# A change to a kernel

A Trainium2 kernel in raw Bass. Each change is traced through the code before it is run; then its result is given, and at the end why.

## The inputs

From the reference program:

~~~python
kernel_name = 'mk_lm_tower_d2_tok_ids256_r4_230e69'
~~~

The reference program's inputs, by name, type and shape:

~~~text
x: int32 [2, 1024]
L0_tok_W: float32 [50257, 64]
L0_attn_Wq: float32 [64, 64]
L0_attn_Wkv: float32 [128, 64]
L0_attn_Wproj: float32 [64, 64]
L0_attn_bproj: float32 [64]
L0_ffn_ln1_w: float32 [64]
L0_ffn_ln2_w: float32 [64]
L0_ffn_wq: float32 [64, 64]
L0_ffn_wk: float32 [32, 64]
L0_ffn_wv: float32 [32, 64]
L0_ffn_wo: float32 [64, 64]
L0_ffn_router_w: float32 [8, 64]
L0_ffn_w1: float32 [8, 170, 64]
L0_ffn_w2: float32 [8, 64, 170]
L0_ffn_w3: float32 [8, 170, 64]
L1_attn_u_w: float32 [192, 64]
L1_attn_u_b: float32 [192]
L1_attn_v_w: float32 [192, 64]
L1_attn_v_b: float32 [192]
L1_attn_o_w: float32 [64, 192]
L1_attn_o_b: float32 [64]
L1_attn_t_w: float32 [64, 64]
L1_attn_t_b: float32 [64]
L1_attn_pos_w: float32 [8, 1]
L1_attn_pos_b: float32 [8]
L1_attn_rpe_lw: float32 [3, 8, 8]
L1_attn_rpe_lb: float32 [3, 8]
L1_attn_out_w: float32 [192, 8]
L1_attn_out_b: float32 [192]
L1_ffn_weight: float32 [64, 64]
L1_ffn_bias: float32 [64]
~~~

## The kernel

This version passes the check below. Parts that the changes do not touch are left out, as marked.

~~~python
from contextlib import ExitStack
import numpy as np
import concourse.bass as bass
from concourse import mybir
F32 = mybir.dt.float32
F32R = mybir.dt.float32r
BF16 = mybir.dt.bfloat16
I32 = mybir.dt.int32
ALU = mybir.AluOpType
ACT = mybir.ActivationFunctionType
AXX = mybir.AxisListType.X
P = 128
B, N, C = 2, 1024, 64
NT = N // P
H1 = 8
NH, NKV, HD = 4, 2, 16
NE, HID = 8, 170
# ... lines 18 to 22 left out
L = N // 2
NB = N // L
NW = 3
WINDOW = {(0, 0): 0, (0, 1): 1, (1, 0): 2, (1, 1): 0}
NU = L // 2 // P
NM = L // P
NK = L // P
CONSTANTS = {n: i + 1 for i, n in enumerate(("geo_zero", "geo_ones", "va1_ones", "va2_zero", "va2_ones", "wst_zero",
# ... lines 31 to 36 left out
TERMS_Q = [0, 0, 0, 1, 1, 2]
TERMS_K = [0, 1, 2, 0, 1, 0]
MROW = 16 * len(TERMS_Q)
KROWS = MROW + 3
TOPK_OFF = float(NE)
LAG = 4
GSLOTS = LAG + 1
ALL_PAIRS = 4 * NPAIR
DOWNS = {(n, n3): [] for n in range(ALL_PAIRS) for n3 in range(3)}
for _n in range(LAG, ALL_PAIRS):
    if _n < 2 * LAG:
        DOWNS[_n, 1] += [m for m in (2 * (_n - LAG) - 1,) if m >= 0]
        DOWNS[_n, 2] += [2 * (_n - LAG)]
# ... lines 50 to 67 stand in the diff
               ("wo2", P), ("v3", 2 * D1), ("u3", 2 * D1), ("o3", 3 * P), ("t3", P), ("w4", P),
               ("bproj", P), ("ub", 2 * D1), ("vb", 2 * D1), ("ob", P), ("tb", P), ("b4", P), ("ln2", P),
               ("ln1", 1), ("mask_c", P), ("mask_k", 16), ("eidx", P), ("enum", P)):
    WCOLS[_n] = (_at, _at + _w)
    _at += _w
WTOT = _at
RCOLS = {}
_at = 0
for _n, _w in (("lag", 2 * P), ("ones", P), ("l0", P), ("l1", P), ("l2", P), ("pw", 1), ("pb", 1), ("b0", 1), ("b1", 1),
               ("b2", 1), ("outw", NW * D1), ("alt", NM * 2)):
# ... lines 78 to 87 left out
def spread(v, dim, n):
    v = v.unsqueeze(dim)
    shape = list(v.shape)
    shape[dim] = n
    return v.broadcast_to(shape)
def build(nc, idx, emb, pe, wpack, rpack, epack, ident, bfc, rope, tm, tu, tk, scr_q, scr_k, out):
    with ExitStack() as ctx:
        def sb(name, shape, dt=F32):
            return ctx.enter_context(nc.sbuf_tensor(name, shape, dt))
        def sem(name):
            return ctx.enter_context(nc.semaphore(name))
        ps = ctx.enter_context(nc.psum_tensor("ps", [P, 8, 512], F32))
        idx_s = sb("idx_s", [P, NT * B], I32)
        w = sb("w", [P, WTOT])
        rp = sb("rp", [P, RTOT])
        ew = sb("ew", [P, ETOT - NSPLIT])
        idt = sb("idt", [P, P])
        bfc_s = sb("bfc_s", [P, 3 * P + B * NPAIR * P], BF16)
        arena = sb("arena", [P, 2 * NT * N])
        tu_s = sb("tu_s", [P, 2, NU, L])
        tk_s = sb("tk_s", [P, 2, NK, L // 2])
        h = sb("h", [P, NT, B, C])
        xc = sb("xc", [P, NT, B, C])
        sq = sb("sq", [P, NT, B, C])
        x1 = sb("x1", [P, NT, B, C])
        xT = sb("xT", [P, N])
        st = sb("st", [P, 12, NT * B])
        rw = sb("rw", [P, 8, NT * B * NE])
        def W(name, lo=0, hi=None):
            a, b = WCOLS[name]
            return w[:, a + lo:(b if hi is None else a + hi)]
# ... lines 119 to 121 left out
        def E(name, lo=0, hi=None):
            a, b = ECOLS[name]
            return ew[:, a - NSPLIT + lo:(b if hi is None else a + hi) - NSPLIT]
        def EP(piece, name, lo, hi):
            a = ECOLS[name][0]
            return piece[:, a + lo:a + hi]
        mask_ts, mask_st, ident_b = bfc_s[:, 0:P], bfc_s[:, P:2 * P], bfc_s[:, 2 * P:3 * P]
# ... lines 129 to 131 left out
        def plan(region, *parts):
            at, views = 0, []
            for shape, dt in parts:
                cols = int(np.prod(shape)) // (2 if dt == BF16 else 1)
                v = region[:, at:at + cols]
                at += cols
                v = v if dt == F32 else v.bitcast(dt)
                names = ["a", "b", "c", "d"][:len(shape)]
                if len(shape) > 1:
                    v = v.rearrange("p (%s) -> p %s" % (" ".join(names), " ".join(names)),
                                    **dict(zip(names[1:], shape[1:])))
# ... lines 143 to 152 stand in the diff
        zacc = (xc[:].rearrange("p j b c -> p (j b c)"), sq[:].rearrange("p j b c -> p (j b c)"))
        us, vs, osp, prd = plan(arena, ([NT, 384], F32), ([NT, 384], F32), ([NB * NK, 2, 384], F32), ([4, 2, 384], F32))
        _, yT3 = plan(arena, ([NT, 384], F32), ([NT, 3, P], F32))
        gt2 = sb("gt2", [P, P])
        af = sb("af", [P, NK, 2, NW, D1])
        afx = sb("afx", [P, 2, NW, D1])
# ... lines 159 to 166 stand in the diff
        with ExitStack() as experts:
            e_hi, e_lo, xs = (experts.enter_context(nc.sbuf_tensor(n, sh, F32R)) for n, sh in (
                ("e_hi", [P, NSPLIT]), ("e_lo", [P, NSPLIT]), ("xs", [P, B, N])))
        share = sb("share", [P, 2 * NSPLIT + B * N])
        pe_s, va1, kf1, qf1, qr, kr_, gt, rh, geo = plan(
            share, ([NT, C], F32), ([NT, 132], F32), ([NT, B, C], F32), ([N], F32), ([N], F32), ([N], F32),
            ([2, L], F32), ([4, 2 * P], F32), ([2, NM, 32], F32))
        kr = kr_[0:64]
        veo, y3, ssum = plan(share, ([2, NB, NU, 384], F32), ([2, 384], F32), ([2 * NB, 2, 384], F32))
# ... lines 176 to 180 left out
        def S(name):
            if name not in names:
                names[name] = sem(name)
            return names[name]
        def mm(o, l, r, start=True, stop=True, **kw):
            return nc.tensor.matmul(o, l, r, start=start, stop=stop, **kw)
        block = ctx.enter_context(nc.Block())
        @block.sync
        def _(sp):
            sp.dma_start(idx_s[:], idx).then_inc(ld_idx, 16)
            sp.dma_start(rp[:], rpack).then_inc(ld_rp, 16)
            sp.dma_start(idt[:], ident).then_inc(ld_id, 16)
            sp.dma_start(pe_s[:], pe).then_inc(ld_pe, 16)
            sp.dma_start(w[:], wpack).then_inc(ld_w, 16)
            sp.dma_start(rope_s[:], rope).then_inc(ld_rope, 16)
            sp.dma_start(bfc_s[:], bfc).then_inc(ld_bf, 16)
            sp.wait_ge(gathered[0], 8 * NT * B)
            sp.wait_ge(gathered[1], 8 * NT * B)
            for s in range(2):
                sp.dma_start(tm_s[:, s], tm[s]).then_inc(ld_m, 16)
            sp.dma_start(ew[:], epack[:, NSPLIT:ETOT]).then_inc(ld_e, 16)
# ... lines 202 to 228 stand in the diff
                             sq[:, 4 * a:4 * a + 4].rearrange("p j b c -> p (j b c)")).then_inc(S("stored"), 16)
            sp.wait_ge(S("stored"), 32)
        @block.gpsimd
        def _(pool):
            def step(ins):
                chain[0] += 1
                ins.then_inc(pool_chain, 1)
                pool.wait_ge(pool_chain, chain[0])
# ... lines 237 to 248 left out
            nc.gpsimd.memset(va2[:], 0.0).then_inc(S("constants"), 1)
            pool.wait_ge(S("constants"), CONSTANTS["va2_zero"])
            nc.gpsimd.memset(va2[:, :, :, :, HD:HD + 1], 1.0).then_inc(S("constants"), 1)
# ... lines 252 to 255 left out
            nc.gpsimd.memset(kst[MROW:KROWS], 1.0).then_inc(S("constants"), 1)
# ... lines 257 to 268 left out
            nc.gpsimd.tensor_tensor(veo[:, 1, 1], vs[:, 4:6], vs[:, 6:8], ALU.subtract).then_inc(S("odd"), 1)
            for n in range(NB * NK):
                kt, i = n // NB, n % NB
                for o in range(NB):
                    q = NB * n + o
                    pool.wait_ge(S("prd"), q + 1)
                    if i == 0:
                        dst = osp[:, o * NK + kt]
                    else:
                        dst = ssum[:, (kt % 2) * NB + o]
# ... lines 279 to 281 left out
                    nc.gpsimd.tensor_tensor(dst[:, 0], p1[:, 0], p1[:, 1], ALU.subtract).then_inc(S("part"), 1)
                    nc.gpsimd.tensor_tensor(dst[:, 1], p2[:, 0], p2[:, 1], ALU.add).then_inc(S("part"), 1)
        @block.tensor
        def _(pe):
            def transposes(src, banks, ready, done, values=(1, 2)):
                for j in range(NT):
                    if j % 4 == 0:
                        pe.wait_ge(ready, values[j // 4])
                    ins = nc.tensor.transpose(ps[:, banks + j // 4, (j % 4) * P:(j % 4 + 1) * P],
                                              src[:, j].rearrange("p b c -> p (b c)"), idt[:])
                    if j % 4 == 3:
                        ins.then_inc(done, 1)
# ... lines 294 to 305 left out
            for i in range(LAYERS + 1):
                pe.wait_ge(S("r_sq"), i + 1)
                mm(ps[:, 0, 0:2 * P], RP("ones"), rh[:, 1]).then_inc(S("r_ss"), 1)
                if i < LAYERS:
                    pe.wait_ge(S("r_act"), i + 1)
                    mm(ps[:, 1, 0:2 * P], RP("l%d" % i), rh[:, 3]).then_inc(S("r_lin"), 1)
# ... lines 312 to 316 left out
            for c in range(2):
                pe.wait_ge(S(("xT1_lo", "xT1_hi")[c]), 1)
                mm(ps[:, 4 + c], W("q1"), xT[:, c * 512:(c + 1) * 512]).then_inc(S("q1"), 1)
            pe.wait_ge(S("r_act"), LAYERS + 1)
            nc.tensor.transpose(ps[:, 7, 0:P], rh[:, 3, 0:P], idt[:])
            nc.tensor.transpose(ps[:, 7, P:2 * P], rh[:, 3, P:2 * P], idt[:]).then_inc(S("r_T"), 1)
            KVB = (0, 1, 2, 3)
            for j in range(NT):
                mm(ps[:, KVB[j // 2], (j % 2) * 256:(j % 2 + 1) * 256], xT[:, j * P:(j + 1) * P], W("kv1")).then_inc(S("kv1"), 1)
            keep_warm(6, 6)
            pe.wait_ge(S("constants"), CONSTANTS["va1_ones"])
            for j in range(NT):
# ... lines 329 to 331 left out
                ins = mm(ps[:, 6, 0:P + 1], kf1[:, j].rearrange("p b c -> p (b c)"), va1[:, j, 0:P + 1],
# ... lines 333 to 336 left out
            for j in range(NT):
                ins = mm(ps[:, j // 2, (j % 2) * 256:(j % 2) * 256 + 144], qf1[:, j * P:(j + 1) * P], cbd[:])
# ... lines 339 to 341 left out
            transposes(sq, 4, S("attn1"), S("T1b"))
# ... lines 343 to 345 left out
            for s in range(2):
                for q in range(NM):
                    ins = mm(ps[32 * q:32 * q + 32, 4 + s], geo[:, s, q, :], tm_s[:, s, q, :], tile_position=(0, 32 * q))
                ins.then_inc(S("gf"), 1)
            for q in range(NM):
                a = RCOLS["alt"][0] + 2 * q
                ins = mm(ps[32 * q:32 * q + 32, 6, 0:2], geo[:, 0, q, :], rp[:, a:a + 2], tile_position=(0, 32 * q))
            ins.then_inc(S("gf"), 1)
            pe.wait_ge(S("gt_done"), 4)
            def transfer(n, bank):
                lhs = gt2[:] if n == 2 * NK else gt[:, 1 - n % 2, n // 2 * P:(n // 2 + 1) * P]
                for x in range(2):
                    ins = mm(ps[:, bank + x, 0:288], lhs, RP("outw")[:, x * 288:(x + 1) * 288])
# ... lines 359 to 364 left out
            transposes(sq, 2, S("n2"), S("T2"))
            for name, bank, rows in (("q2", 4, P), ("q2r", 6, P), ("k2", 0, 64), ("k2r", 2, 64)):
                for c in range(2):
                    if name == "q2":
                        pe.wait_ge(S(("xT2_lo", "xT2_hi")[c]), 1)
                    ins = mm(ps[0:rows, bank + c], W(name), xT[:, c * 512:(c + 1) * 512])
                ins.then_inc(S("qk2"), 1)
            pe.wait_ge(S("qrot"), 1)
            for j in range(NT):
                ins = mm(ps[:, 4, j * 64:(j + 1) * 64], xT[:, j * P:(j + 1) * P], W("v2"))
            ins.then_inc(S("v2"), 1)
            pe.wait_ge(S("krot"), 1)
            for n in range(EARLY_AF, 2 * NK + 1):
                transfer(n, 2 * (n - EARLY_AF))
            pe.wait_ge(S("stacks0"), 12 * 16)
# ... lines 380 to 469 stand in the diff
                pe.wait_ge(S("fhl"), 2 * half + 2)
                for b in range(B):
                    bank = (0, 4)[b] + half
                    for j in range(4 * half, 4 * half + 4):
                        ins = nc.tensor.transpose(ps[:, bank, (j % 4) * P:(j % 4 + 1) * P],
                                                  fhl[:, j, b].rearrange("p q c -> p (q c)"), idt[:])
                    ins.then_inc(S("Te"), 1)
            pe.wait_ge(S("e_split"), 2)
            pe.wait_ge(S("xs_lo"), B)
            for b in range(B):
                pe.wait_ge(S("xs_hi"), b + 1)
                for j in range(NT):
                    o = ps[:, 6, (j * B + b) * 8:(j * B + b + 1) * 8]
                    mm(o, xs[:, b, j * P:(j + 1) * P], EP(e_hi, "rt", 0, 8), start=True, stop=False)
                    ins = mm(o, xs[:, b, j * P:(j + 1) * P], EP(e_lo, "rt", 0, 8), start=False, stop=True)
# ... lines 485 to 487 left out
            def up(t, pr, n3):
# ... lines 489 to 495 left out
                for m, name in enumerate(("w1", "w3")):
                    o = ps[:, 2 * (n % 3) + m]
                    mm(o, EP(e_hi, name, tile * P, (tile + 1) * P), rhs, start=True, stop=False)
                    ins = mm(o, EP(e_lo, name, tile * P, (tile + 1) * P), rhs, start=False, stop=True)
                ins.then_inc(S("up"), 1)
            def down(t, pr):
# ... lines 502 to 507 left out
                mm(ps[:, 7], selw(b, pr), wst[:, hf * 512:(hf + 1) * 512]).then_inc(S("wbp"), 1)
                pe.wait_ge(S("gated"), 3 * (n + 1))
                o = ps[:, 6]
                for k in range(2):
                    e = 2 * pr + k
                    mm(o[64 * k:64 * k + 64], E("w2m", e * 64, (e + 1) * 64), gh[:, n % GSLOTS, k, :], start=True, stop=False,
                       tile_position=(0, 64 * k), skip_group_check=True)
                mm(o, E("w2r", pr * P, (pr + 1) * P), gh[:, n % GSLOTS, 2, :], start=False, stop=True,
                   skip_group_check=True).then_inc(S("down"), 1)
            def experts_out(t):
# ... lines 518 to 521 left out
                for j in range(4 * hf, 4 * hf + 4):
                    ins = mm(ps[:, hf, (j % 4) * P + b * 64:(j % 4) * P + b * 64 + 64], zacc[b][:, j * P:(j + 1) * P], E("ii"))
# ... lines 524 to 542 left out
            def uv(n):
                tile = n % NT
                at = (tile // 4) * L + (1 - tile // 2 % 2) * (L // 2) + tile % 2 * P
                bank = 4 + n % 4 if n < NT else tile
                mm(ps[:, bank, 0:384], xT[:, at:at + P], W(("v3", "u3")[n // NT])).then_inc(S("uv"), 1)
# ... lines 548 to 617 left out
        def _(act):
            chain = [0]
            def step(ins):
                chain[0] += 1
                ins.then_inc(act_chain, 1)
                act.wait_ge(act_chain, chain[0])
            def evac(bank, done_wait, value, out_sem, scale=None):
                act.wait_ge(done_wait, value)
                if scale is None:
                    nc.scalar.copy(xT[:, 0:512], ps[:, bank]).then_inc(out_sem, 1)
                else:
                    nc.scalar.activation(xT[:, 0:512], ps[:, bank], ACT.Copy, scale=scale).then_inc(out_sem, 1)
            def squares(i, src):
                for a in range(2):
                    act.wait_ge(S("centred"), 2 * i + a + 1)
                    nc.scalar.activation(sq[:, 4 * a:4 * a + 4], src[:, 4 * a:4 * a + 4], ACT.Square).then_inc(S("squared"), 1)
# ... lines 634 to 640 left out
            nc.scalar.activation(rh[:, 0], RP("lag"), ACT.Identity, scale=RP("pw"), bias=RP("pb")).then_inc(S("r_h"), 1)
            for i in range(LAYERS):
# ... lines 643 to 645 left out
                nc.scalar.activation(rh[:, 2], ps[:, 0, 0:2 * P], ACT.Sqrt, scale=1.0 / R).then_inc(S("r_rms"), 1)
# ... lines 647 to 652 left out
            nc.scalar.activation(rh[:, 2], ps[:, 0, 0:2 * P], ACT.Sqrt, scale=1.0 / R).then_inc(S("r_rms"), 1)
            evac(2, S("T1"), 1, S("xT1_lo"))
            next_function(ACT.Exp)
            act.wait_ge(S("qmin"), 1)
            nc.scalar.activation(qf1[:], tmp[:], ACT.Exp).then_inc(S("qexp"), 1)
            for a in range(2):
                act.wait_ge(S("kmin"), a + 1)
                nc.scalar.activation(kf1[:, 4 * a:4 * a + 4], kf1[:, 4 * a:4 * a + 4], ACT.Exp).then_inc(S("kexp"), 1)
            for a in range(2):
                act.wait_ge(S("kf1"), a + 1)
                nc.scalar.copy(va1[:, 4 * a:4 * a + 4, 0:P].rearrange("p j (b c) -> p j b c", b=B),
# ... lines 664 to 666 left out
            for s in range(2):
                act.wait_ge(S("gf"), s + 1)
                nc.scalar.copy(gt[:, s], ps[:, 4 + s]).then_inc(S("gt_done"), 1)
            nc.scalar.copy(gt2[:, 1:P], ps[:, 4, 1:P]).then_inc(S("gt_done"), 1)
            act.wait_ge(S("gf"), 3)
            nc.scalar.copy(gt2[:, 0:1], ps[:, 6, 0:1]).then_inc(S("gt_done"), 1)
            def af_copy(n, bank):
                act.wait_ge(S("afp"), n + 1)
                dst = afx[:, 1] if n == 2 * NK else af[:, n // 2, n % 2]
                nc.scalar.copy(dst.rearrange("p d c -> p (d c)").rearrange("p (x c) -> p x c", x=2),
                               ps[:, bank:bank + 2, 0:288]).then_inc(S("af_done"), 1)
# ... lines 678 to 686 left out
            next_function(ACT.Exp)
            evac(2, S("T2"), 1, S("xT2_lo"), scale=W("ln1"))
            act.wait_ge(S("gf"), 3)
            act.wait_ge(S("qrot"), 2)
            nc.scalar.copy(pieces_q[:, 0], qr[:]).then_inc(S("rounded"), 1)
            act.wait_ge(S("qrot"), 3)
            nc.scalar.copy(pieces_k[0:64, 0], kr[:]).then_inc(S("rounded"), 1)
            act.wait_ge(S("rest"), 1)
            nc.scalar.copy(pieces_q[:, 1], tmp[:]).then_inc(S("rounded"), 1)
            act.wait_ge(S("rest"), 2)
            nc.scalar.copy(pieces_k[0:64, 1], qf1[0:64]).then_inc(S("rounded"), 1)
            act.wait_ge(S("v2"), 1)
            act.wait_ge(S("constants"), CONSTANTS["va2_ones"])
            nc.scalar.copy(va2[:, :, :, :, 0:HD],
                           ps[:, 4].rearrange("p (j b k d) -> p j b k d", j=NT, b=B, k=NKV)).then_inc(S("va2"), 1)
            for n in range(EARLY_AF, 2 * NK + 1):
# ... lines 703 to 725 stand in the diff
            act.wait_ge(S("mean_squares"), NORMS["var2b"])
            nc.scalar.activation(st[:, 3], st[:, 2], ACT.Sqrt).then_inc(S("roots"), 1)
            next_function(ACT.Exp)
            for b in range(B):
                act.wait_ge(S("Te"), b + 1)
                nc.scalar.copy(xs[:, b, 0:512], ps[:, (0, 4)[b]]).then_inc(S("xs_lo"), 1)
            act.wait_ge(S("lmax"), 1)
            nc.scalar.activation(rw[:, 1], rw[:, 0], ACT.Exp).then_inc(S("lexp"), 1)
            next_function(ACT.Silu)
            for n in range(ALL_PAIRS):
                for n3 in range(3):
# ... lines 737 to 741 left out
                    for d in DOWNS[n, n3]:
# ... lines 743 to 745 left out
                        nc.scalar.copy(wb[:, d % 2], ps[:, 7]).then_inc(S("wb"), 1)
                if n == LAG - 1:
                    act.wait_ge(S("wT"), 1)
                    act.wait_ge(S("constants"), CONSTANTS["wst_zero"])
                    nc.scalar.copy(wst[0:96], ps[0:96, 6:8].rearrange("p a t -> p (a t)")).then_inc(S("wst"), 1)
# ... lines 751 to 756 left out
            nc.scalar.copy(xT[:, 0:L // 2], ps[:, 2, 0:L // 2][:, ::-1]).then_inc(S("xT3_lo"), 1)
            nc.scalar.copy(xT[:, L // 2:L], ps[:, 2, L // 2:L]).then_inc(S("xT3_lo"), 1)
            def y_columns(n):
                act.wait_ge(S("yTp"), n + 1)
                src = ps[:, 4 + n % 2, 0:384].rearrange("p (c t) -> p c t", c=3)
                nc.scalar.copy(yT3[:, n], src[:, :, ::-1] if n % 2 else src).then_inc(S("yT3"), 1)
            for n in range(2 * NT):
                act.wait_ge(S("uv_read"), n + 1)
                dst = (vs if n < NT else us)[:, n % NT]
                nc.scalar.activation(dst, dst, ACT.Silu).then_inc(S("uv_silu"), 1)
            next_function(ACT.Sqrt)
            for unit in range(NB * NU):
# ... lines 769 to 771 left out
                nc.scalar.copy(tmp[:, 0:384], ps[:, 2 * (unit % 2), 0:384]).then_inc(S("inv_even"), 1)
# ... lines 773 to 780 left out
            nc.scalar.activation(st[:, 3], st[:, 2], ACT.Sqrt, scale=1.0 / D1).then_inc(S("roots"), 1)
# ... lines 782 to 792 left out
        def _(dve):
            V = nc.vector
            chain = [0]
            def step(ins):
                chain[0] += 1
                ins.then_inc(dve_chain, 1)
                dve.wait_ge(dve_chain, chain[0])
            def evac(bank, done_wait, value, out_sem, scale=None):
                dve.wait_ge(done_wait, value)
                if scale is None:
                    V.tensor_copy(xT[:, 512:N], ps[:, bank]).then_inc(out_sem, 1)
                else:
                    V.tensor_scalar(xT[:, 512:N], ps[:, bank], scale, None, ALU.mult).then_inc(out_sem, 1)
# ... lines 806 to 832 left out
            def scale_rows(dst, src, k, done):
                for a in range(2):
                    V.tensor_tensor(half3(dst, a), half3(src, a), spread(hst(k, a), 2, C), ALU.mult).then_inc(done, 1)
# ... lines 836 to 863 left out
            def embed(a):
# ... lines 865 to 867 left out
                js = slice(4 * a, 4 * a + 4)
# ... lines 869 to 884 left out
            for d in range(NW):
# ... lines 886 to 888 left out
                V.tensor_tensor(geo[:, 1, :, d * GR:d * GR + R], plus, minus, ALU.subtract).then_inc(S("geo_done"), 1)
# ... lines 890 to 895 left out
            for a in range(2):
                g = slice(8 * a, 8 * a + 8)
# ... lines 898 to 907 left out
            den = rw[:, 0].rearrange("p (j g) -> p j g", g=16)
            for a in range(2):
                js = slice(4 * a, 4 * a + 4)
                dve.wait_ge(S("nd1"), a + 1)
                step(V.tensor_scalar(den[:, js], nd[:, js, P:144], 1e-6, None, ALU.max))
                step(V.reciprocal(den[:, js], den[:, js]))
                V.tensor_tensor(sq[:, js].rearrange("p j b (g d) -> p j (b g) d", d=8),
                                nd[:, js, 0:P].rearrange("p j (g d) -> p j g d", d=8),
                                spread(den[:, js], 3, 8), ALU.mult).then_inc(S("attn1"), 1)
# ... lines 917 to 928 left out
            scale_rows(sq, x1, 7, S("n2"))
            evac(3, S("T2"), 2, S("xT2_hi"), scale=W("ln1"))
            dve.wait_ge(ld_rope, 16)
            dve.wait_ge(S("qk2"), 1)
            step(V.tensor_tensor(qr[:], ps[:, 4:6].rearrange("p a t -> p (a t)"), rope_s[:, 0], ALU.mult))
            dve.wait_ge(S("qk2"), 2)
            V.tensor_tensor(tmp[:], ps[:, 6:8].rearrange("p a t -> p (a t)"), rope_s[:, 1], ALU.mult).then_inc(S("qrot"), 1)
# ... lines 936 to 939 left out
            step(V.tensor_tensor(kr[:], ps[0:64, 0:2].rearrange("p a t -> p (a t)"), rope_s[0:64, 0], ALU.mult))
            V.tensor_tensor(tmp[0:64], ps[0:64, 2:4].rearrange("p a t -> p (a t)"), rope_s[0:64, 1], ALU.mult).then_inc(S("krot"), 1)
# ... lines 942 to 944 left out
            for n, (x, pcs, t) in enumerate(((qr[:], pieces_q, tmp[:]), (kr[:], pieces_k[0:64], qf1[0:64]))):
                dve.wait_ge(S("rounded"), n + 1)
                V.tensor_tensor(t, x, pcs[:, 0], ALU.subtract).then_inc(S("rest"), 1)
            for n, (pcs, t) in enumerate(((pieces_q, tmp[:]), (pieces_k[0:64], qf1[0:64]))):
                dve.wait_ge(S("rounded"), n + 3)
                V.tensor_tensor(pcs[:, 2], t, pcs[:, 1], ALU.subtract).then_inc(S("k_pieces"), 1)
            dve.wait_ge(S("k_pieces"), 2)
            dve.wait_ge(ld_e, 32)
            dve.wait_ge(S("af_done"), 2 * NK + 2)
# ... lines 954 to 1001 stand in the diff
                V.tensor_tensor(half2(x1, a), half2(x1, a), ps[:, 2 + a], ALU.add).then_inc(S("centred"), 1)
            square_sums(2)
            V.tensor_scalar(st[:, 2], st[:, 1], 1.0 / C, 1e-6, ALU.mult, ALU.add).then_inc(S("mean_squares"), 1)
            dve.wait_ge(S("roots"), NORMS["rms2b"])
            step(V.reciprocal(st[:, 4], st[:, 3]))
            for a in range(2):
                step(V.tensor_tensor(half3(xc, a), half3(x1, a), spread(hst(4, a), 2, C), ALU.mult))
                step(V.tensor_tensor(halfj(xc, a), halfj(xc, a), spread(W("ln2"), 1, 4), ALU.mult))
                hi, lo = (fhl[:, 4 * a:4 * a + 4, :, q, :].rearrange("p j b c -> p (j b) c") for q in range(2))
                V.tensor_copy(hi.bitcast(F32R), half3(xc, a)).then_inc(S("fhl"), 1)
                dve.wait_ge(S("fhl"), 2 * a + 1)
                V.tensor_tensor(lo, half3(xc, a), hi, ALU.subtract).then_inc(S("fhl"), 1)
            for b in range(B):
                dve.wait_ge(S("Te"), 3 + b)
                V.tensor_copy(xs[:, b, 512:N], ps[:, (1, 5)[b]]).then_inc(S("xs_hi"), 1)
            step(V.tensor_tensor(flat2(h), flat2(h), flat2(x1), ALU.add))
            g3 = lambda k: rw[:, k].rearrange("p (g e) -> p g e", e=NE)
# ... lines 1019 to 1022 left out
            step(V.tensor_reduce(st[:, 5], lg, AXX, ALU.max))
            V.tensor_tensor(g3(0), lg, each(st[:, 5]), ALU.subtract).then_inc(S("lmax"), 1)
# ... lines 1025 to 1035 left out
            step(V.tensor_reduce(st[:, 6], g3(1), AXX, ALU.add))
            step(V.reciprocal(st[:, 6], st[:, 6]))
            step(V.tensor_tensor(g3(2), g3(1), each(st[:, 6]), ALU.mult))
            for k in range(2):
                probs = g3(2 + k)
                step(V.tensor_reduce(st[:, 7 + k], probs, AXX, ALU.max))
# ... lines 1042 to 1044 left out
                step(V.tensor_reduce(st[:, 9], g3(4), AXX, ALU.min))
# ... lines 1046 to 1068 left out
            V.tensor_tensor(pieces_w[2], r16, pieces_w[1], ALU.subtract).then_inc(S("wpc"), 1)
# ... lines 1070 to 1080 left out
            V.tensor_copy(xT[:, L:L + L // 2], ps[:, 3, 0:L // 2][:, ::-1]).then_inc(S("xT3_hi"), 1)
            V.tensor_copy(xT[:, L + L // 2:N], ps[:, 3, L // 2:L]).then_inc(S("xT3_hi"), 1)
            def uv_bias(n):
                dve.wait_ge(S("uv"), n + 1)
                bank = 4 + n % 4 if n < NT else n % NT
                dst = (vs if n < NT else us)[:, n % NT]
                V.tensor_tensor(dst, ps[:, bank, 0:384], W("vb" if n < NT else "ub"), ALU.add).then_inc(S("uv_read"), 1)
# ... lines 1088 to 1091 left out
            V.tensor_tensor(veo[:, 1, 0], vs[:, 0:2], vs[:, 2:4], ALU.subtract).then_inc(S("even"), 1)
# ... lines 1093 to 1101 left out
            for n in range(NB * NK):
                kt, i = n // NB, n % NB
                dve.wait_ge(S("spec"), n + 1)
                pcs = ps[:, 2 * (n % 4):2 * (n % 4) + 2, 0:384].rearrange("p s (b c) -> p s b c", b=B)
# ... lines 1106 to 1125 left out
            for unit in range(NB * NU):
# ... lines 1127 to 1131 left out
                V.tensor_tensor(y3[:, 1], tmp[:, 0:384], odd, ALU.subtract).then_inc(S("inv_read"), 1)
                dve.wait_ge(S("inv_read"), unit + 1)
                at = 4 * (unit // NU) + unit % NU
                V.tensor_tensor(y3[:, 0], y3[:, 0], us[:, at], ALU.mult).then_inc(S("y3"), 1)
                V.tensor_tensor(y3[:, 1], y3[:, 1], us[:, at + NU], ALU.mult).then_inc(S("y3"), 1)
            for a in range(2):
                dve.wait_ge(S("o3"), a + 1)
                V.tensor_tensor(half2(xc, a), half2(xc, a), ps[:, 6 + a], ALU.subtract).then_inc(S("d3"), 1)
# ... lines 1140 to 1160 left out
            for a in range(2):
                dve.wait_ge(S("o4"), a + 1)
                V.tensor_tensor(half2(sq, a), half2(h, a), ps[:, 4 + a], ALU.add).then_inc(S("final"), 1)
# ... lines 1164 to 1193 left out
def kernel(**inputs):
# ... lines 1195 to 1208 left out
    def put(name, m):
        lo, hi = WCOLS[name]
        wp[:m.shape[0], lo:hi] = m.reshape(m.shape[0], -1)
    rows = lambda v, n=1: np.broadcast_to(np.tile(v, n)[None], (P, v.size * n))
# ... lines 1213 to 1242 left out
    def rput(name, m):
        lo, hi = RCOLS[name]
        rp[:, lo:hi] = m
    groups = P // R
    side = np.arange(L, dtype=f32).reshape(NM, P)
    lag = np.zeros((2 * groups, P), f32)
    lag[:NW * 2 * NM] = np.concatenate([mid + sign * side for mid in (0, L, -L) for sign in (1, -1)])
# ... lines 1250 to 1260 left out
    ow = np.zeros((NM, 32, NW, D1), f32)
# ... lines 1262 to 1267 left out
    for name, key in (("w1", "L0_ffn_w1"), ("w3", "L0_ffn_w3")):
        src = a[key]
        t = np.zeros((12, P, C), f32)
        for pr in range(NPAIR):
            for k in range(2):
                t[3 * pr + k] = src[2 * pr + k, :P]
                t[3 * pr + 2, 64 * k:64 * k + REM] = src[2 * pr + k, P:]
# ... lines 1275 to 1291 left out
    for b in range(B):
        for pr in range(NPAIR):
            for k in range(2):
                for pc in range(3):
                    c0 = 3 * P + (b * NPAIR + pr) * P + 64 * k
                    bfc[32 * pc + b * NE + 2 * pr + k, c0:c0 + 64] = 1.0
    bfc = bfc.astype(ml_dtypes.bfloat16)
    idx = np.ascontiguousarray(a["x"].reshape(B, NT, P).transpose(2, 1, 0).reshape(P, NT * B))
    arrays = {"idx": idx, "emb": np.ascontiguousarray(a["L0_tok_W"]), "pe": positions(), "wpack": wp, "rpack": rp,
# ... lines 1301 to 1307 stand in the diff
    r = _run(nc, [arrays], core_ids=[0])
    o = r.results[0]["out"]
    return np.ascontiguousarray(np.asarray(o).reshape(P, NT, B, C).transpose(2, 1, 0, 3).reshape(B, N, C))
~~~

## The check

Each version is built for the chip and then run in the instruction-level simulator with its race detector on. The run must end, and the outputs must be finite and agree with the reference within bounds. A version can fail by a data race, a semaphore race, a deadlock, NaN or inf, wrong values, a read of memory that it has not written, or a refusal by the build. The simulator fills memory that was never written with NaN and refuses most reads of bytes that still belong to an earlier tile.

## Change 1, to the kernel above

~~~diff
--- before.py
+++ after.py
@@ -50,18 +50,20 @@
     else:
         DOWNS[_n, 2] += [_n - 1]
 DOWNS[ALL_PAIRS - 1, 2].append(ALL_PAIRS - 1)
-ROW_CHUNKS = [(hh, i, c) for hh in range(NH) for i in range(NT) for c in range(i // 4 + 1)]
-EARLY = 12
-WIDE = len(ROW_CHUNKS) + EARLY
+UNITS = [(0, 0), (1, 0), (0, 1), (1, 1)]
+ROWS = [(u, hh, i, k) for u, (b, c) in enumerate(UNITS) for hh in range(NH) for i in range(4 * c, 4 * c + 4)
+        for k in range(c + 1)]
+COLS = [(u, j, pair) for u, (b, c) in enumerate(UNITS) for j in range(4 * c + 4) for pair in range(2)]
+ITEMS = [(u, j) for u, j, pair in COLS if pair == 0]
+ROWS_UP_TO = [sum(r[0] <= u for r in ROWS) for u in range(4)]
+ITEMS_UP_TO = [sum(r[0] <= u for r in ITEMS) for u in range(4)]
+WIDE = 34
+PAUSE_ROWS = 81
+MAX_BANK = (7, 7, 6, 7)
 def row_bank(n):
     return n % 6 if n < WIDE else n % 2
 def row_free(n):
-    return n - 5 if n < WIDE + 2 else n - 1
-def col_heads(j):
-    return [(hh,) for hh in range(NH)] if j < 4 else [(0, 1), (2, 3)]
-COL_STEPS = [(j, heads) for j in range(NT) for heads in col_heads(j)]
-def col_steps(b, j):
-    return b * len(COL_STEPS) + sum(len(col_heads(i)) for i in range(j + 1))
+    return 1 + max([m for m in range(n) if row_bank(m) == row_bank(n)], default=-1)
 WCOLS = {}
 _at = 0
 for _n, _w in (("q1", P), ("kv1", 2 * P), ("proj1", P), ("q2", P), ("q2r", P), ("k2", 64), ("k2r", 64), ("v2", 64),
@@ -143,10 +145,10 @@
                 views.append(v)
             assert at <= region.shape[1], (at, region.shape)
             return views
-        qst, kst, yT, pt = plan(arena, ([B * NH, N], BF16), ([B * NKV, N], BF16), ([B, N], F32), ([2, NH, N], F32))
-        _, _, _, pieces_q, pieces_k, e_raw = plan(arena, ([B * NH, N], BF16), ([B * NKV, N], BF16), ([B, N], F32),
+        qst, kst, yT, pt = plan(arena, ([2, B * NH, 512], BF16), ([B * NKV, N], BF16), ([B, N], F32), ([4, NH, 512], F32))
+        _, _, _, pieces_q, pieces_k, e_raw = plan(arena, ([2, B * NH, 512], BF16), ([B * NKV, N], BF16), ([B, N], F32),
                                                   ([3, N], BF16), ([3, N], BF16), ([NSPLIT], F32))
-        _, _, rope_s, tm_s = plan(arena, ([B * NH, N], BF16), ([B * NKV, N], BF16), ([2, N], F32), ([2, NM, L], F32))
+        _, _, rope_s, tm_s = plan(arena, ([2, B * NH, 512], BF16), ([B * NKV, N], BF16), ([2, N], F32), ([2, NM, L], F32))
         fhl, sil, gh, wb, zp_ = plan(arena, ([NT, B, P], F32), ([2, 512], F32), ([GSLOTS, 3, 512], F32),
                                      ([2, 512], F32), ([2, 512], F32))
         fhl = fhl.rearrange("p j b (q c) -> p j b q c", q=2)
@@ -159,8 +161,8 @@
         cbd = sb("cbd", [P, 144])
         tmp = sb("tmp", [P, N])
         va2 = sb("va2", [P, NT, B, NKV, 32])
-        mrow = sb("mrow", [32, 3, P], BF16)
-        mtmp = sb("mtmp", [32, P])
+        mrow = sb("mrow", [16, 2, 3, P], BF16)
+        mtmp = sb("mtmp", [16, P])
         wpc = sb("wpc", [P, NT, 3, 32], BF16)
         unused = sb("unused", [1, 16])
         wst = sb("wst", [P, N], BF16)
@@ -202,27 +204,30 @@
             sp.wait_ge(S("gf"), 3)
             sp.dma_start(e_raw, epack[:, 0:NSPLIT]).then_inc(ld_e, 16)
             sp.wait_ge(S("k_pieces"), 1)
-            sp.dma_start(scr_q.rearrange("s p t -> p s t"), pieces_q).then_inc(S("scr_q_written"), 16)
+            for c in range(2):
+                sp.dma_start(scr_q[:, c].rearrange("s p t -> p s t"), pieces_q[:, :, c * 512:(c + 1) * 512]).then_inc(
+                    S("scr_q_written"), 16)
             sp.wait_ge(S("k_pieces"), 2)
             sp.dma_start(scr_k.rearrange("s p t -> p s t"), pieces_k[0:64]).then_inc(S("scr_k_written"), 16)
-            for b in range(B):
-                sp.wait_ge(S("scr_q_written"), 16)
+            sp.wait_ge(S("scr_q_written"), 32)
+            for c in range(2):
                 for n, pc in enumerate(TERMS_Q):
-                    sp.dma_start(qst[16 * n:16 * n + 16, b * NH:(b + 1) * NH],
-                                 scr_q[pc, b * 64:(b + 1) * 64].rearrange("(g d) t -> d g t", d=HD)).then_inc(S("stacks%d" % b), 16)
-                sp.wait_ge(S("scr_k_written"), 16)
-                for n, pc in enumerate(TERMS_K):
-                    sp.dma_start(kst[16 * n:16 * n + 16, b * NKV:(b + 1) * NKV],
-                                 scr_k[pc, b * 32:(b + 1) * 32].rearrange("(g d) t -> d g t", d=HD)).then_inc(S("stacks%d" % b), 16)
+                    sp.dma_start(qst[16 * n:16 * n + 16, c],
+                                 scr_q[pc, c].rearrange("(g d) t -> d g t", d=HD)).then_inc(S("stacks%d" % c), 16)
+                if c == 0:
+                    sp.wait_ge(S("scr_k_written"), 16)
+                    for n, pc in enumerate(TERMS_K):
+                        sp.dma_start(kst[16 * n:16 * n + 16], scr_k[pc].rearrange("(g d) t -> d g t", d=HD)).then_inc(
+                            S("stacks0"), 16)
             for s in range(2):
                 sp.dma_start(tu_s[:, s], tu[s]).then_inc(ld_u, 16)
             for s in range(2):
                 sp.dma_start(tk_s[:, s], tk[s]).then_inc(ld_k, 16)
-            for b in range(B):
-                sp.wait_ge(S("max_pieces"), b + 1)
+            for u, (b, c) in enumerate(UNITS):
+                sp.wait_ge(S("max_pieces"), u + 1)
                 for pc in range(3):
-                    sp.dma_start(qst[MROW + pc:MROW + pc + 1, b * NH:(b + 1) * NH, :],
-                                 mrow[:, pc, :]).then_inc(S("max_rows"), 16)
+                    sp.dma_start(qst[MROW + pc:MROW + pc + 1, c, b * NH:(b + 1) * NH],
+                                 mrow[:, u % 2, pc, :]).then_inc(S("max_rows%d" % u), 16)
             for a in range(2):
                 sp.wait_ge(S("final"), a + 1)
                 sp.dma_start(out[:, a * 512:(a + 1) * 512],
@@ -380,90 +385,90 @@
             pe.wait_ge(S("constants"), CONSTANTS["k_ones"])
             pe.wait_ge(S("af_done"), 2 * NK + 2)
             pe.wait_ge(ld_bf, 16)
-            def score_rows(b, n):
-                hh, i, c = ROW_CHUNKS[n]
-                n += b * len(ROW_CHUNKS)
-                if n >= 6:
-                    pe.wait_ge(S("max_read"), row_free(n))
-                bank = row_bank(n)
-                wd = min(512, (i + 1) * P - c * 512)
-                last = c == i // 4
-                ins = mm(ps[:, bank, 0:wd], qst[0:MROW, b * NH + hh, i * P:(i + 1) * P],
-                         kst[0:MROW, b * NKV + hh // 2, c * 512:c * 512 + wd], start=True, stop=not last)
-                if last:
-                    ins = mm(ps[:, bank, wd - P:wd], ident_b, mask_ts, start=False, stop=True)
-                ins.then_inc(S("rows"), 1)
-            def score_cols(b, step_n):
-                j, heads = COL_STEPS[step_n]
-                n = b * len(COL_STEPS) + step_n
-                if n < 2:
-                    pe.wait_ge(S("max_read"), WIDE - 2 + 2 * n)
-                else:
+            rows_at = [0]
+            def rows_to(end):
+                for n in range(rows_at[0], min(end, len(ROWS))):
+                    u, hh, i, k = ROWS[n]
+                    b, c = UNITS[u]
+                    if n == ROWS_UP_TO[1]:
+                        pe.wait_ge(S("stacks1"), 6 * 16)
+                    if row_free(n):
+                        pe.wait_ge(S("max_read"), row_free(n))
+                    wd = min(512, (i + 1) * P - k * 512)
+                    last = k == c
+                    o = ps[:, row_bank(n), 0:wd]
+                    ins = mm(o, qst[0:MROW, c, b * NH + hh, (i - 4 * c) * P:(i - 4 * c + 1) * P],
+                             kst[0:MROW, b * NKV + hh // 2, k * 512:k * 512 + wd], start=True, stop=not last)
+                    if last:
+                        ins = mm(o[:, wd - P:wd], ident_b, mask_ts, start=False, stop=True)
+                    ins.then_inc(S("rows"), 1)
+                    rows_at[0] = n + 1
+            def max_transpose(u):
+                pe.wait_ge(S("max_all"), u + 1)
+                if u >= 2:
+                    pe.wait_ge(S("yT"), u - 1)
+                nc.tensor.transpose(ps[0:16, MAX_BANK[u], 0:P], rw[:, u, 0:16], idt[:]).then_inc(S("maxT"), 1)
+            def score_cols(n):
+                u, j, pair = COLS[n]
+                b, c = UNITS[u]
+                if n == 0:
+                    pe.wait_ge(S("max_read"), WIDE)
+                if n >= 2:
                     pe.wait_ge(S("exp_done"), n - 1)
-                bank = 2 + 2 * (n % 2)
+                if (j, pair) == (0, 0):
+                    pe.wait_ge(S("max_rows%d" % u), 48)
+                lo = max(j * P, c * 512)
+                diag = lo == j * P
                 for x in range(2):
-                    c, hh = (x, heads[0]) if len(heads) == 1 else (1, heads[x])
-                    lo = max(j * P, c * 512)
-                    diag = lo == j * P
-                    ins = mm(ps[:, bank + x, lo - c * 512:512], kst[0:KROWS, b * NKV + hh // 2, j * P:(j + 1) * P],
-                             qst[0:KROWS, b * NH + hh, lo:(c + 1) * 512], start=True, stop=not diag)
+                    o = ps[:, 2 + 2 * (n % 2) + x, lo - c * 512:512]
+                    ins = mm(o, kst[0:KROWS, b * NKV + pair, j * P:(j + 1) * P],
+                             qst[0:KROWS, c, b * NH + 2 * pair + x, lo - c * 512:512], start=True, stop=not diag)
                     if diag:
-                        ins = mm(ps[:, bank + x, lo - c * 512:lo - c * 512 + P], ident_b, mask_st, start=False, stop=True)
+                        ins = mm(o[:, 0:P], ident_b, mask_st, start=False, stop=True)
                 ins.then_inc(S("cols"), 1)
-            def weighted(b, j, c):
-                if c < j // 4:
-                    return
-                pe.wait_ge(S("exp_done"), col_steps(b, j))
-                if b == 1 and j == 0:
-                    pe.wait_ge(S(("yT_lo", "yT_hi")[c]), 1)
-                lo = max(j * P, c * 512)
+            def weighted(v):
+                u, j = ITEMS[v]
+                b, c = UNITS[u]
+                pe.wait_ge(S("exp_done"), 2 * (v + 1))
+                if j == 0 and u >= 2:
+                    pe.wait_ge(S("yT"), u - 1)
+                lo = max(j * P, c * 512) - c * 512
                 for hh in range(NH):
-                    ins = mm(ps[32 * hh:32 * hh + 32, 6 + c, lo - c * 512:512], va2[:, j, b, hh // 2, :],
-                             pt[:, j % 2, hh, lo:(c + 1) * 512], start=(j == 0), stop=(j == 4 * c + 3),
-                             tile_position=(0, 32 * hh))
-                if c == 1:
-                    ins.then_inc(S("pv"), 1)
-            def y_transposes(b, half):
-                pe.wait_ge(S(("yT_lo", "yT_hi")[half]), b + 1)
-                for j in range(4 * half, 4 * half + 4):
-                    ins = nc.tensor.transpose(ps[:, half, (j % 4) * P:(j % 4 + 1) * P], yT[:, b, j * P:(j + 1) * P], idt[:])
+                    ins = mm(ps[32 * hh:32 * hh + 32, 6 + u % 2, lo:512], va2[:, j, b, hh // 2, :],
+                             pt[:, v % 4, hh, lo:512], start=(j == 0), stop=(j == 4 * c + 3), tile_position=(0, 32 * hh))
+                ins.then_inc(S("pv"), 1)
+            def y_transposes(u):
+                b, c = UNITS[u]
+                pe.wait_ge(S("yT"), u + 1)
+                if u >= 2:
+                    pe.wait_ge(S("yn"), u - 1)
+                for j in range(4 * c, 4 * c + 4):
+                    ins = nc.tensor.transpose(ps[:, u % 2, (j % 4) * P:(j % 4 + 1) * P], yT[:, b, j * P:(j + 1) * P], idt[:])
                 ins.then_inc(S("yTT"), 1)
-            for n in range(len(ROW_CHUNKS)):
-                score_rows(0, n)
-            pe.wait_ge(S("stacks1"), 12 * 16)
-            for n in range(EARLY // 2):
-                score_rows(1, n)
-            pe.wait_ge(S("max_all"), 1)
-            nc.tensor.transpose(ps[0:32, 6, 0:P], rw[:, 0, 0:32], idt[:]).then_inc(S("maxT"), 1)
-            for n in range(EARLY // 2, EARLY):
-                score_rows(1, n)
-            todo = list(range(EARLY, len(ROW_CHUNKS)))
-            pe.wait_ge(S("max_rows"), 48)
+            rows_to(ROWS_UP_TO[0] + 6)
+            max_transpose(0)
+            rows_to(WIDE)
+            max_transpose(1)
             pe.wait_ge(S("va2"), 1)
-            for b in range(B):
-                for n, (j, heads) in enumerate(COL_STEPS):
-                    score_cols(b, n)
-                    for _ in range(min(2, len(todo))):
-                        score_rows(1, todo.pop(0))
-                    if b == 0 and n == len(COL_STEPS) - 4:
-                        pe.wait_ge(S("max_all"), 2)
-                        nc.tensor.transpose(ps[0:32, 0, 0:P], rw[:, 1, 0:32], idt[:]).then_inc(S("maxT"), 1)
-                    if j >= 1 and heads[-1] == 1:
-                        weighted(b, j - 1, 0)
-                    if j >= 1 and heads[-1] == 3:
-                        weighted(b, j - 1, 1)
-                    if b == 1 and j == 1 and heads[-1] == 3:
-                        pe.wait_ge(S("max_pieces"), 2)
-                        y_transposes(0, 0)
-                        y_transposes(0, 1)
-                    if b == 1 and j == 6 and heads[-1] == 3:
-                        pe.wait_ge(S("yn"), 1)
-                        y_transposes(1, 0)
-                weighted(b, NT - 1, 1)
-                if b == 0:
-                    pe.wait_ge(S("max_rows"), 96)
-            y_transposes(1, 1)
-            transposes(sq, 4, S("yn"), S("T2b"), values=(2, 3))
+            for n, (u, j, pair) in enumerate(COLS):
+                if n and u != COLS[n - 1][0] and u == 2:
+                    weighted(ITEMS_UP_TO[1] - 1)
+                    max_transpose(2)
+                    rows_to(PAUSE_ROWS)
+                score_cols(n)
+                rows_to(rows_at[0] + 2)
+                if (u, j, pair) == (2, 4, 1):
+                    max_transpose(3)
+                v = n // 2
+                if pair == 1 and v >= 1 and v - 1 != ITEMS_UP_TO[1] - 1:
+                    weighted(v - 1)
+                if u == 3 and pair == 1 and j in (2, 4, 6):
+                    if j == 2:
+                        pe.wait_ge(S("max_pieces"), 4)
+                    y_transposes(j // 2 - 1)
+            weighted(len(ITEMS) - 1)
+            y_transposes(3)
+            transposes(sq, 4, S("yn"), S("T2b"), values=(2, 4))
             projection("xT2b", "wo2", 2, S("o2"))
             keep_warm(28, 7)
             for half in range(2):
@@ -703,23 +708,22 @@
                 af_copy(n, 2 * (n - EARLY_AF))
             act.wait_ge(S("af_done"), 1)
             nc.scalar.copy(afx[:, 0], af[:, 0, 0]).then_inc(S("af_done"), 1)
-            for b in range(B):
-                for step_n, (j, heads) in enumerate(COL_STEPS):
-                    n = b * len(COL_STEPS) + step_n
-                    act.wait_ge(S("cols"), n + 1)
-                    if b * NT + j >= 2 and heads[0] == 0:
-                        act.wait_ge(S("pv"), b * NT + j - 1)
-                    bank = 2 + 2 * (n % 2)
-                    if len(heads) == 1:
-                        dst = pt[:, j % 2, heads[0], j * P:N]
-                        src = ps[:, bank:bank + 2].rearrange("p a t -> p (a t)")[:, j * P:N]
-                    else:
-                        dst = pt[:, j % 2, heads[0]:heads[1] + 1, j * P:N]
-                        src = ps[:, bank:bank + 2, j * P - 512:512]
-                    nc.scalar.activation(dst, src, ACT.Exp, scale=HD ** -0.5).then_inc(S("exp_done"), 1)
-                    if (j, heads[-1]) == (5, NH - 1):
-                        act.wait_ge(S("pv"), b * NT + 4)
-                        nc.scalar.copy(yT[:, b, 0:512], ps[:, 6]).then_inc(S("yT_lo"), 1)
+            def take_sums(u):
+                b, c = UNITS[u]
+                act.wait_ge(S("pv"), ITEMS_UP_TO[u])
+                nc.scalar.copy(yT[:, b, c * 512:(c + 1) * 512], ps[:, 6 + u % 2]).then_inc(S("yT"), 1)
+            for n, (u, j, pair) in enumerate(COLS):
+                v, c = n // 2, UNITS[u][1]
+                act.wait_ge(S("cols"), n + 1)
+                if v >= 4 and pair == 0:
+                    act.wait_ge(S("pv"), v - 3)
+                lo = max(j * P, c * 512) - c * 512
+                bank = 2 + 2 * (n % 2)
+                nc.scalar.activation(pt[:, v % 4, 2 * pair:2 * pair + 2, lo:512], ps[:, bank:bank + 2, lo:512],
+                                     ACT.Exp, scale=HD ** -0.5).then_inc(S("exp_done"), 1)
+                if (j, pair) == (1, 1) and u >= 1:
+                    take_sums(u - 1)
+            take_sums(3)
             next_function(ACT.Sqrt)
             evac(4, S("T2b"), 1, S("xT2b_lo"))
             squares(2, x1)
@@ -954,48 +958,37 @@
             V.tensor_copy(e_hi[:], e_raw).then_inc(S("e_split"), 1)
             dve.wait_ge(S("e_split"), 1)
             V.tensor_tensor(e_lo[:], e_raw, e_hi[:].bitcast(F32), ALU.subtract).then_inc(S("e_split"), 1)
-            def maxima(b):
-                mx = rw[:, b, 0:32]
-                m2 = rw[:, 2 + b, 0:32]
-                for n, (hh, i, c) in enumerate(ROW_CHUNKS):
-                    n += b * len(ROW_CHUNKS)
+            for u in range(4):
+                mx, m2 = rw[:, u, 0:16], rw[:, 4 + u, 0:16]
+                for n, (ru, hh, i, k) in enumerate(ROWS):
+                    if ru != u:
+                        continue
                     dve.wait_ge(S("rows"), n + 1)
-                    wd = min(512, (i + 1) * P - c * 512)
-                    dst = (mx if c == 0 else m2)[:, hh * NT + i:hh * NT + i + 1]
-                    V.tensor_reduce(dst, ps[:, row_bank(n), 0:wd], AXX, ALU.max).then_inc(S("max_read"), 1)
-                at = (b + 1) * len(ROW_CHUNKS)
-                dve.wait_ge(S("max_read"), at)
-                a3 = mx.rearrange("p (h i) -> p h i", i=NT)[:, :, 4:NT]
-                b3 = m2.rearrange("p (h i) -> p h i", i=NT)[:, :, 4:NT]
-                step(V.tensor_tensor(a3, a3, b3, ALU.max))
+                    wd = min(512, (i + 1) * P - k * 512)
+                    col = 4 * hh + i % 4
+                    V.tensor_reduce((mx if k == 0 else m2)[:, col:col + 1], ps[:, row_bank(n), 0:wd], AXX,
+                                    ALU.max).then_inc(S("max_read"), 1)
+                dve.wait_ge(S("max_read"), ROWS_UP_TO[u])
+                if UNITS[u][1] == 1:
+                    step(V.tensor_tensor(mx, mx, m2, ALU.max))
                 V.tensor_scalar(mx, mx, -1.0, None, ALU.mult).then_inc(S("max_all"), 1)
-                dve.wait_ge(S("maxT"), b + 1)
-                if b == 1:
-                    dve.wait_ge(S("max_rows"), 48)
-                bank = 6 if b == 0 else 0
-                step(V.tensor_copy(mrow[:, 0], ps[0:32, bank, 0:P]))
-                step(V.tensor_tensor(mtmp[:], ps[0:32, bank, 0:P], mrow[:, 0], ALU.subtract))
-                step(V.tensor_copy(mrow[:, 1], mtmp[:]))
-                V.tensor_tensor(mrow[:, 2], mtmp[:], mrow[:, 1], ALU.subtract).then_inc(S("max_pieces"), 1)
-            maxima(0)
-            maxima(1)
-            def divide(b, js):
-                y = ps[:, 0:2].rearrange("p a (j h d) -> p (a j) h d", j=4, h=NH)[:, js]
-                dn = rw[:, 4 + b, 0:32].rearrange("p (j h) -> p j h", h=NH)[:, js]
+                dve.wait_ge(S("maxT"), u + 1)
+                if u >= 2:
+                    dve.wait_ge(S("max_rows%d" % (u - 2)), 48)
+                pcs, src = mrow[:, u % 2], ps[0:16, MAX_BANK[u], 0:P]
+                step(V.tensor_copy(pcs[:, 0], src))
+                step(V.tensor_tensor(mtmp[:], src, pcs[:, 0], ALU.subtract))
+                step(V.tensor_copy(pcs[:, 1], mtmp[:]))
+                V.tensor_tensor(pcs[:, 2], mtmp[:], pcs[:, 1], ALU.subtract).then_inc(S("max_pieces"), 1)
+            for u, (b, c) in enumerate(UNITS):
+                dve.wait_ge(S("yTT"), u + 1)
+                js = slice(4 * c, 4 * c + 4)
+                y = ps[:, u % 2].rearrange("p (j h d) -> p j h d", j=4, h=NH)
+                dn = rw[:, 4 + b, 16 * c:16 * c + 16].rearrange("p (j h) -> p j h", h=NH)
                 step(V.tensor_copy(dn, y[:, :, :, HD]))
                 step(V.reciprocal(dn, dn))
                 V.tensor_tensor(sq[:, js, b, :].rearrange("p j (h d) -> p j h d", d=HD), y[:, :, :, 0:HD],
                                 spread(dn, 3, HD), ALU.mult).then_inc(S("yn"), 1)
-            dve.wait_ge(S("pv"), NT)
-            V.tensor_copy(yT[:, 0, 512:N], ps[:, 7]).then_inc(S("yT_hi"), 1)
-            dve.wait_ge(S("yTT"), 2)
-            divide(0, slice(0, NT))
-            dve.wait_ge(S("yTT"), 3)
-            divide(1, slice(0, 4))
-            dve.wait_ge(S("pv"), 2 * NT)
-            V.tensor_copy(yT[:, 1, 512:N], ps[:, 7]).then_inc(S("yT_hi"), 1)
-            dve.wait_ge(S("yTT"), 4)
-            divide(1, slice(4, NT))
             evac(5, S("T2b"), 2, S("xT2b_hi"))
             for a in range(2):
                 dve.wait_ge(S("o2"), a + 1)
@@ -1301,7 +1294,7 @@
               "epack": ep, "ident": np.eye(P, dtype=f32), "bfc": bfc, "rope": rope_tables(), "tm": tm, "tu": tu, "tk": tk}
     nc = _bacc.Bacc("TRN2", target_bir_lowering=False, num_devices=1)
     args = {n: nc.dram_tensor(n, v.shape, mybir.dt.from_np(v.dtype), kind="ExternalInput").ap() for n, v in arrays.items()}
-    args["scr_q"] = nc.dram_tensor("scr_q", (3, P, N), BF16, kind="Internal").ap()
+    args["scr_q"] = nc.dram_tensor("scr_q", (3, 2, P, N // 2), BF16, kind="Internal").ap()
     args["scr_k"] = nc.dram_tensor("scr_k", (3, 64, N), BF16, kind="Internal").ap()
     args["out"] = nc.dram_tensor("out", (P, NT * B * C), F32, kind="ExternalOutput").ap()
     build(nc, **args)
~~~

### Trace

1. Hunks in order.
 - Tables: ROW_CHUNKS/COL_STEPS become UNITS, ROWS, COLS, ITEMS; WIDE=34, PAUSE_ROWS=81, MAX_BANK, row_free by search.
 - Plans: qst becomes [2, 8, 512] bf16, pt [4, NH, 512], the same column totals (8·1024 bf16; 8192 fp32).
 - mrow becomes [16, 2, 3, P], mtmp [16, P].
 - sync: scr_q split by c; stacks0/stacks1 counts; max_rows0..3.
 - tensor: rows_to, max_transpose, score_cols, weighted, y_transposes, main loop, "T2b" values (2, 4).
 - scalar: take_sums, exp loop. vector: maxima and divide loops. scr_q shape.

2. Counts. UNITS u=0:(b0,c0), 1:(b1,c0), 2:(b0,c1), 3:(b1,c1). ROWS per unit: c=0 gives 16, c=1 gives 32; total 96. ROWS_UP_TO=[16,32,64,96]. COLS: 8,8,16,16, total 48. ITEMS 4,4,8,8; ITEMS_UP_TO=[4,8,16,24].

3. Stacks. stacks0 gets 6 (q) + 6 (k) DMAs = 12·16, the unchanged wait `S("stacks0"), 12 * 16`. stacks1 gets 6·16, waited at n == 32 (`ROWS_UP_TO[1]`), the first c=1 read. Row n=16 (u=1, c=0) reads qst[:,0], and batch 1 of kst, both under stacks0. The scr_q writes use `pieces_q[:, :, c*512...]` of [P,3,512] to a [p,s,t] view; both sides match. Does "scr_q_written" at 32 cover both writes? Two DMAs total 32, so yes, the full total. k_pieces 1 is the q piece; pieces_q[:,0] and [:,1] were written by scalar and vector waited `rounded`. Good.
 Source `scr_q[pc, c]` is [128,512], "(g d) t -> d g t", d=16, g=8; destination `qst[16n:16n+16, c]` is [16,8,512]. Shapes agree.

4. mrow DMA: source `mrow[:, u % 2, pc, :]` is 16 partitions × 128 = 2048 elements; destination `qst[MROW+pc:…, c, b*NH:(b+1)*NH]` is [1,4,512] = 2048. Order: mx column col = 4·hh + i%4, transposed to partition col, so (hh, i%4, t) is hh, then 512 tokens. Right. The shapes differ, as did the earlier [1,4,1024] against [32,128]; the form is the same in kind and sizes are equal.

5. Row banks. n<34: n%6; n≥34: n%2. Row 34 uses bank 0; last earlier use is 30; row_free=31. Row 35: bank 1, earlier 31, 32. Row 36: 35. Each waits until its predecessor in the bank is read. MAX_BANK: u=0 bank 7, u=1 bank 7, u=2 bank 6, u=3 bank 7.
 Is bank 6/7 free initially? Transposed early transfers used banks 2(n-EARLY_AF)…; `af_done` 2·NK+2 waits all these out. Row 0..5 banks 0–5 are also covered; v2 in bank 4 is read by va2 before af copies in scalar order (`af_copy` loop follows va2, af_done increments on in-order completion).

6. Prologue. rows_to(22): rows 0–21. max_transpose(0) waits max_all 1: vector needs rows 0..15, no more. Then bank 7, maxT 1. Vector waits maxT 1, makes pieces, max_pieces 1, then reads rows 16+. Row 16 in PE waits max_read for row 10 (11): available. Row 21 needs row 15 (16): available. rows_to(34): row 22 needs max_read 17, i.e. row 16, read after maxT(0), which is issued. Rows 22–33 are fine: row 33 needs 28. max_transpose(1) needs max_all 2, rows to 31: issued. Bank 7 transposes 0 and 1: does the second overwrite before the vector reads the first? max_all 2 comes after vector's pieces of u=0 with step waits; the last bank-7 read is the `mtmp` step, completed. Ordered.

7. `rw[:, u, 0:16]` is a 128×16 input, giving [16,128] out; ident idt[:] 128. Previously 32 columns; legal. rw indices 0..7: m2 is rw[:,4+u], up to 7, of 8 rows. divide's dn = rw[:,4+b, 16c:16c+16]. For b=0: row 4, b=1: row 5; m2 in rows 4, 5 are unused at c=0 (k only 0). m2 for u=2 is row 6 and u=3 is row 7. No conflict. Row width NT·B·NE=128. Fine. m2 and dn are written and read on vector alone.

8. score_cols n=0: waits max_read 34 (rows 0–33 all read). Vector must reach rows 32, 33, which are u=2: needs maxT 2 first, issued. In u=2, rows 32.. follow pieces(1). Good. Does max_rows0 48 arrive? sync waits max_pieces 1; and does u=0's mrow DMA need anything else? `tu`, `tk` DMA starts before have no printed wait. Cols 0 uses banks 2,3; col 1 uses 4,5; later wait exp_done n-1, i.e. exp of n-2. Good. After 34, row banks 0–1 only.

9. Main loop, row supply. Before col 0: 34. After each col +2: after n cols, 34+2n. u=0,1 are 16 cols: 34+32=66 by the end of col 15. Vector in u=2 stops after row 63 at maxT 3. Rows 64, 65: row 64 needs row 62 (63), row 65 needs 64. Fine: at n=15 rows_to(66). Then n=16: weighted(7), max_transpose(2) waits max_all 3 (rows to 63, issued). rows_to(81): row 66 needs row 64 read, after maxT 3, issued. Row 80 needs 79. Vector's u=2 pieces step needs `max_rows0` 48, fine. No cycle there.
 In max_transpose(2), `S("yT")` ≥ 1: take_sums(0) by scalar occurs after exp n with (j,pair)==(1,1), u=1: n = 8+3 = 11, waiting pv 4. Weighted(3) was issued after col n=9 (v=4, v-1=3), before. Good. Bank 6 transposed for u=2 after yT 1, bank 6 held u=0's sums: read out. Bank 6 then is overwritten by weighted of u=2 (v=8), which needs the vector's read of maxT(2).

10. Question: is weighted(8) into bank 6 ordered after vector reading ps[0:16, 6]? weighted(8) follows score_cols n=16.. and (2,0,0) waits `max_rows2` 48, whose DMA waits max_pieces 3. The read precedes that. Closed. u=3: max_transpose(3) at (2,4,1), n=16+9=25, bank 7, needs yT≥2. take_sums(1): after exp for u=2 (1,1), n=19, waits pv 8; weighted(7) was issued. Bank 7 overwritten by u=3's weighted(16) after max_rows3. Closed. max_all 4 needs rows up to 95: rows count after n=16: 83, … each +2: after n=22 it is 95, n=23 covers 96. At n=25 all issued. Row 95 needs row 93: vector flows freely after maxT 3. Vector u=3 needs max_rows1: fine.

11. Exp slots: pt[:, v%4]. Exp of item v≥4 waits pv ≥ v-3, i.e. weighted(v-4) done. For v=8 (n=16): pv 5; weighted(4) issued. PE's weighted lags by one item; at n=2v, weighted(v-2) issued. Skip case: v-1==7 skipped at n=17, done at n=16. Order of pv: 7 then 8.., contiguous. PE waits in weighted(v): exp_done 2(v+1); needs cols 2v+1 issued, true. At n=16 weighted(7) waits exp_done 16 = exp for cols 0–15; take_sums(0) at exp 11 waits pv 4, issued. Fine.
 Exp columns: with c=0, lo = j·128 ; c=1 j≥4 lo=j·128−512; weighted reads the same `lo:512`. j<4 with c=1: lo=0. Consistent. Accumulation start j==0 covers 0:512; stop at 4c+3. Bank quadrants differ by hh; first_mm clears only its own quadrant.

12. weighted j==0, u≥2 waits yT u-1: u=2 → yT 1 (bank 6), u=3 → yT 2 (bank 7). u=1 uses bank 7 first: weighted(4) after maxT(1) was read? score_cols (1,0,0) waits max_rows1. And u=0 bank 6: no prior user after af. Good.

13. y_transposes: at u==3, j=2 → y(0), j=4 → y(1), j=6 → y(2), final y(3). Banks u%2: 0,1,0,1, row banks. Before y(0) PE waits max_pieces 4, so all rows read. y(0) waits yT 1, y(1) yT 2, y(2) yT 3: take_sums(2) after exp of u=3 (1,1), n=35, waits pv 16: weighted(15) at n=33. Fine. y(2) waits yn 1, y(3) yn 2: bank freed. Final yT 4: take_sums(3) waits pv 24.
 Bank 7 for the maxT(3) read vs take_sums(1): ordered by yT 2. Scalar reads of banks 2–5 against vector's row banks 0–1: disjoint from row 34 onward, and rows <34 are read before col 0.

14. Divide: y = ps[:, u%2] as (j h d), d=32; dn [128,4,4]. sq[:, js, b] written; "yn" order u0: c0b0, u1: c0b1, u2, u3. T2b values (2,4): half 0 needs both c0, half 1 needs all four. transposes into banks 4, 5: last exp reads of bank 4/5? n=47 uses banks 4,5; exp_done 48 waited by weighted(23). Good. yn counts: any other waiter of "yn" or "max_read", "pv", "yT_lo" in omitted lines cannot be seen. Vector sq write: earlier readers of sq (T2) long complete.

15. tu/tk and arena: yT and pt share with rope_s, tm_s and pieces, e_raw. yT sits at rope_s: qk2 rope reads finish before. pt sits after yT, over pieces/e_raw. e_raw is read by vector at e_split; the exp writes pt. Is pt ordered after e_raw read? Vector does e_split before max_read 1, and col 0 waits max_read 34, so exp 0 follows. e_lo's completion precedes through queue order only: V.tensor_copy, wait, tensor_tensor e_lo, then reduces. The reduce increments come 34 instructions later on a strict FIFO engine; the old path was similar. pieces_q/pieces_k sit under pt too: DMA reads to scratch finished before stacks, which rows wait on: stacks0 follows scr_q_written 32 and scr_k_written. Good. qst occupies its former range; geo/share differ.

16. mrow reuse: u=2 waits max_rows0 48, u=3 max_rows1 48, separate semaphores per unit. Within max_rows the full 48 is required. max_rows DMA write into qst[MROW..] versus score rows reads qst[0:MROW]: disjoint partitions. Scalar-engine waits on `cols` order the exp's reads of the score banks.
 Operand starts: qst partitions 96–98 by DMA; kst[0:KROWS]=99. Vector writes mrow from ps 16 partitions, start 0. Legal. Inputs ps plus mrow: one PSUM input. mm outputs ≤512 columns.

17. Semaphore count: max_rows becomes four names and yT_lo/hi one: net +2; the total cannot be formed. SBUF: mrow grows from 768 to 1536 bytes per partition; the total sum cannot be formed.

18. Nothing traced fails. The riskiest new access is bank 6/7 shared by max transposes and sums; `pe.wait_ge(S("max_rows%d" % u), 48)` and `pe.wait_ge(S("yT"), u - 1)` close it. The remaining risk is SBUF space (+768 bytes) and left-out lines. The forecast is that the check passes.

Verdict before the run: it passes the check (chance of passing: 77 in 100).

### Result

The version passed the check.

## Why change 1 passed

A near version failed with a semaphore race:

~~~text
SemaphoreRace: PE (I-557) waits for semaphore $123 max_rows >= 48, which can be met by SP (I-96) (incremented it to 16), SP (I-97) (incremented it to 32), SP (I-98) (incremented it to 48) and also by SP (I-98) (incremented it to 48), SP (I-100) (incremented it to 64), SP (I-101) (incremented it to 80): on hardware the wait may pass after either.
~~~

From that version to this one:

~~~diff
--- before.py
+++ after.py
@@ -228,5 +228,5 @@
                 for pc in range(3):
                     sp.dma_start(qst[MROW + pc:MROW + pc + 1, c, b * NH:(b + 1) * NH],
-                                 mrow[:, u % 2, pc, :]).then_inc(S("max_rows"), 16)
+                                 mrow[:, u % 2, pc, :]).then_inc(S("max_rows%d" % u), 16)
             for a in range(2):
                 sp.wait_ge(S("final"), a + 1)
@@ -417,5 +417,5 @@
                     pe.wait_ge(S("exp_done"), n - 1)
                 if (j, pair) == (0, 0):
-                    pe.wait_ge(S("max_rows"), 48 * (u + 1))
+                    pe.wait_ge(S("max_rows%d" % u), 48)
                 lo = max(j * P, c * 512)
                 diag = lo == j * P
@@ -975,5 +975,5 @@
                 dve.wait_ge(S("maxT"), u + 1)
                 if u >= 2:
-                    dve.wait_ge(S("max_rows"), 48 * (u - 1))
+                    dve.wait_ge(S("max_rows%d" % (u - 2)), 48)
                 pcs, src = mrow[:, u % 2], ps[0:16, MAX_BANK[u], 0:P]
                 step(V.tensor_copy(pcs[:, 0], src))
~~~

The easiest place to break was the hand-over of the max rows. `mrow` now has two slots (`mrow[:, u % 2, pc, :]`), and the vector engine waits for an earlier unit's DMAs only when `u >= 2`. The sync queue waits on `max_pieces` alone, so unit 1's three DMAs can start while unit 0's three are still in flight.

On one shared `max_rows`, each DMA adding 16, a count of 48 would not prove that unit 0's three had landed. The near version waited for `48 * (u + 1)` there. Its run stopped on PE `I-557`: 48 "can be met by" `I-96`, `I-97`, `I-98` and also through `I-98`, `I-100`, `I-101`, the last two likely unit 1's. Here `S("max_rows%d" % u)` receives only one unit's three DMAs, so 48 is its whole total; the vector wait on `max_rows%d` for `u - 2` has the same form.

The rule is in the message, and the Trainium skill's DMA page gives it too: two DMAs in flight on one semaphore can meet a wait for less than their total early; the page's cure is one semaphore per in-flight slot.

In the kernel before the change one `max_rows` was safe, because `dve.wait_ge(S("max_rows"), 48)` came before the second batch's pieces and so before its DMAs.

The trace in hindsight. The forecast was right. Step 16 came nearest, with "separate semaphores per unit" and "the full 48 is required", but it did not say that two units' DMAs overlap. Steps 10 and 18 used the same wait only to order the bank reads.

False: step 15, "34 instructions later". The 34th reduce is the 44th vector instruction after the `e_lo` subtract, because each of the first two units adds one negation and four piece instructions. The order it argues for is unaffected. Step 5's "Transposed early transfers" is also misnamed: `transfer` issues plain matmuls, and the ones on those banks are the later ones, from `EARLY_AF` on; its wait on `af_done` holds.

The pass settles the open SBUF space in step 17 for the build and simulator. Step 14's "long complete" for the T2 reads of `sq` has a printed support that it did not cite: the vector engine's `evac(3, S("T2"), 2, S("xT2_hi"), scale=W("ln1"))` waits for both halves of those transposes; any other reader may lie in left-out lines, and the simulator reported no race there. The chip was not run.

To carry over. When a staging buffer is doubled and the wait between successive batches of DMAs goes away, check whether a semaphore shared by the batches can reach its threshold through the later batch's DMAs; one semaphore per batch, waited at its full total, closes that.
